# A change to a kernel

A Trainium2 kernel in raw Bass for eight cores. Each change is traced through the code before it is run; then its result is given, and at the end why.

## The inputs

From the reference program:

~~~python
kernel_name = 'mk_adaln_d1_jaxref_1024_30a9f1'
~~~

The reference program's inputs, by name, type and shape, before any split over the cores:

~~~text
L0_attn_x: float32 [8, 4096, 1024]
L0_attn_ln1_w: float32 [1024]
L0_attn_ln1_b: float32 [1024]
L0_attn_q_w: float32 [1024, 1024]
L0_attn_q_b: float32 [1024]
L0_attn_k_w: float32 [1024, 1024]
L0_attn_k_b: float32 [1024]
L0_attn_v_w: float32 [1024, 1024]
L0_attn_v_b: float32 [1024]
L0_attn_o_w: float32 [1024, 1024]
L0_attn_o_b: float32 [1024]
L0_attn_ln2_w: float32 [1024]
L0_attn_ln2_b: float32 [1024]
L0_attn_fc_w: float32 [4096, 1024]
L0_attn_fc_b: float32 [4096]
L0_attn_proj_w: float32 [1024, 4096]
L0_attn_proj_b: float32 [1024]
L0_ffn_w_gate: float32 [4096, 1024]
L0_ffn_w_up: float32 [4096, 1024]
L0_ffn_w_down: float32 [1024, 4096]
L0_c: float32 [8, 1024]
L0_wmod: float32 [1024, 6144]
~~~

## The kernel

This version passes the check below. Parts that the changes do not touch are left out, as marked.

~~~python
import numpy as np
import ml_dtypes
from contextlib import ExitStack
import concourse.bass as bass
import concourse.mybir as mybir
from concourse.bass_utils import run_bass_kernel_spmd
F32 = mybir.dt.float32
BF16 = mybir.dt.bfloat16
F16 = mybir.dt.float16
FP8 = mybir.dt.float8e4
I32 = mybir.dt.int32
I8 = mybir.dt.int8
# ... lines 13 to 21 left out
CX = 256
def build_nc(ttot=TTOT):
    NX = ttot // CX
    NP = NX
    NT = ttot // 128
# ... lines 27 to 186 left out
    TR = P[3][:, :].bitcast(BF16)
    XB = [P[0], P[1], P[2]]
    SA, SB, NUM, DEN = P[4], P[5], P[6], P[7]
# ... lines 190 to 192 left out
    UB = [P[1], P[2]]
# ... lines 194 to 241 left out
    s_s = sem("s_s")
# ... lines 243 to 266 left out
            if kind == "kq":
                xadd(("kq", c, n), kq_act, 16 * c + 2 * n + 2)
            elif kind == "v":
                xadd(("v", c, n), v_out, 4 * c + n + 1)
            elif c >= 2:
                xadd(("o", c - 2, n), o_out, 4 * (c - 2) + n + 1)
        if c == CM:
            for n in range(4):
                xadd(("m", 0, n), mod_ev, n + 1)
    OAFTER = (4, 6, 8, 10)
    for u in range(16):
        xadd(("f", 0, u), gelu_out, 2 * u + 2)
        if u in OAFTER:
            n = OAFTER.index(u)
            xadd(("o", NX - 2, n), o_out, 4 * (NX - 2) + n + 1)
    for n in range(4):
        xadd(("o", NX - 1, n), o_out, 4 * (NX - 1) + n + 1)
    puse = []
    pidx = {}
    P0B = [P[4], P[5], P[6], P[7]]
    p0free = [(at_mask, 8 * NX), (at_mask, 8 * NX), (at_num, 4 * NX), (at_rec, 4 * NX)]
    for c in range(1, NP):
        for u in range(16):
            pidx[("f", c, u)] = len(puse)
            puse.append((gelu_out, 32 * c + 2 * u + 2))
        for u in range(4):
            pidx[("p", c, u)] = len(puse)
            puse.append((pj_t, 4 * c + u + 1))
    xlast = [max(u for u in range(len(xuse)) if u % 3 == b) for b in range(3)]
    pfirst = [(pj_t, u + 1) for u in range(3)] + [xuse[u] for u in xlast]
    FCORD = list(range(16)) + list(range(24, 32)) + list(range(16, 24))
    PJPART = (0, 2, 3, 1)
    def hbt(c, j):
        return hb[(c % 4) * 2 + j]
    def x2_stored(c, j):
        return x2_st[2 * (c % 2) + j], 16 * (c // 2 + 1)
    bg = [[] for _ in range(NP)]
    stats = [("stat", w, b) for w in range(3) for b in range(64)]
# ... lines 305 to 318 stand in the diff
    def share(steps, chunks, room):
        done = 0
        for k, c in enumerate(chunks):
            upto = len(steps) * sum(room[:k + 1]) // sum(room)
            bg[c].extend(steps[done:upto])
            done = upto
    share(stats, list(range(CS + 1)), [5] + [10] * CS)
    tch = list(range(CS + 1, CT + 1))
    share(tern, tch, [6 if c in MODC else 10 for c in tch])
    bgflat = [st for c in range(NP) for st in bg[c]]
    bgbase = [0]
    for c in range(NP):
        bgbase.append(bgbase[-1] + len(bg[c]))
    nterns = {}
    tcount = 0
    for q, st in enumerate(bgflat):
        if st[0] == "tern":
            nterns[q] = tcount
            tcount += 1
    def tern_slot(n):
        return n % 4 if n < NFIRST else n % 8
    def g_group(b):
        r, cc = b // 8, b % 8
        return 4 * (r % 4) + cc % 4, 2 * (r // 4) + cc // 4
    stored = [0] * 8
    n_store = []
    last_in = {}
    tern_free = []
    g_slots = {}
    for n in range(192):
        w, b = tern[n][1:]
        sl = tern_slot(n)
        free = []
        if sl in last_in:
            w0, b0 = tern[last_in[sl]][1:]
            if w0 or g_group(b0)[1] != 1:
                free.append((w8_st[sl], 16 * stored[sl]))
            if w0 == 0:
# ... lines 357 to 403 left out
    with nc.Block() as block:
        @block.sync
        def _(s):
# ... lines 407 to 563 left out
                if kind == "tern" and w == 0 and g_group(b)[1] == 3:
                    m = g_group(b)[0]
                    s.wait_ge(t_sum, 4 * m + 4)
                    for x in range(4):
                        s.dma_start(out=scr_g7[m % 4, :, GT1 + x, m // 4, :], in_=tt[x][:]
                                    ).then_inc(tt_st, 16)
            def bg_loads(qs):
                for q in qs:
                    if q >= 3:
                        s.wait_ge(prep_used, q - 2)
                    s.dma_start(out=prep[q % 3][:], in_=bg_src(bgflat[q])
                                ).then_inc(prep_in[q % 3], 16)
                    if q >= 3:
                        bg_store(q - 3)
                    if q >= 4:
                        g_store(q - 4)
            def x1_load(i):
                s.wait_ge(x1_st[i % 2], 16 * (i // 2 + 1))
                if i < 4:
                    last = (2 * NP - 2) % 4
                    s.wait_ge(pj_out, 4 * NP if i in (last, last + 1) else 4 * (NP - 1))
                else:
                    s.wait_ge(f_xq, i - 3)
                s.dma_start(out=x1r[i % 4][:], in_=scr_x1[128 * i:128 * (i + 1), :]
                            ).then_inc(x2_in[i % 4], 16)
            def x1_again(i):
                if i < 4:
                    s.wait_ge(f_xq, NT - 3 + i)
                else:
                    s.wait_ge(out_st[i % 4], 32 * (i // 4))
                s.dma_start(out=x1r[i % 4][:], in_=scr_x1[128 * i:128 * (i + 1), :]
                            ).then_inc(x2_in[i % 4], 16)
            def a_load(i, x):
                tile = 2 * i + x // 2
                s.wait_ge(pt_st[x % 2], 16 * (tile + 1))
                if i == 0:
                    s.wait_ge(f_u, 8 * NT - 12 + 4 * (x // 2))
                elif i == 1:
# ... lines 602 to 607 stand in the diff
                parts = bg_parts(c)
                if c > 0 and c + 1 < NP:
                    x2_load(2 * (c + 1))
                    x2_load(2 * (c + 1) + 1)
                for j in range(2):
                    if c > 0:
                        s.wait_ge(x1_st[j], 16 * c)
                    else:
                        s.wait_ge(*x2_stored(NX - 1, j))
                    s.dma_start(out=xp[j][:], in_=xtile(2 * c + j)).then_inc(xp_in[j], 16)
# ... lines 618 to 623 stand in the diff
                        g_store(q)
                    s.wait_ge(row_st, 64)
                    for sl in range(8):
                        s.wait_ge(w8_st[sl], 16 * stored[sl])
                    s.wait_ge(tt_st, 64 * 16)
# ... lines 629 to 636 stand in the diff
                            s.dma_start(out=Uw[:, 2 * j + h, :, :], in_=scr_u8[j + 4 * h]
                                        ).then_inc(w_in[j], 16)
                    s.wait_ge(fc_mm, 32 * NP)
                    for j in range(2):
                        s.dma_start(out=G7[:, j], in_=scr_g7[j]).then_inc(w_in[j], 16)
                for pi in range(2, 6):
                    bg_loads(parts[pi])
                    for m in range(2):
                        if c == MODC[m] + 1 and pi == 5:
                            s.wait_ge(mod_fix, 17 + m)
                            s.dma_start(out=scr_mod[m:m + 1, :], in_=acc[0:1, :]
                                        ).then_inc(row_st, 16)
                    if pi % 2 == 1:
                        j = (pi - 2) // 2
                        i = 2 * c + j
# ... lines 652 to 657 stand in the diff
            def pt_store(tile, half):
                s.wait_ge(f_pT, 4 * tile + 2 * half + 2)
                s.dma_start(out=scr_p[tile, half], in_=pT[half][:]).then_inc(pt_st[half], 16)
            def dq_load(m):
                if m > 0:
                    s.wait_ge(t_sum, 64 + 4 * m)
                s.dma_start(out=dq[:], in_=scr_dq[:, m]).then_inc(dq_in, 16)
            def dt_store(m):
                s.wait_ge(t_sum, 64 + 4 * m + 4)
                s.dma_start(out=scr_dt[:, m], in_=dt[:]).then_inc(tt_st, 16)
            def d_load(g, group):
                if g == 0:
                    s.wait_ge(tt_st, TT0 + 16 * 16)
                s.wait_ge(g_p, 7 * (group + 1))
                for dst, src in (((DB11, scr_dq[:, :, 0, :]),),
                                 ((DT2, scr_dt[:, :, 1, :]), (DB21, scr_dq[:, :, 2, :])),
# ... lines 674 to 681 stand in the diff
                sums = DM0 <= i < DM0 + 8
                m = 2 * (i - DM0)
                if last:
                    for j in range(4):
                        x1_again(j)
                if sums:
                    dq_load(m)
                if last:
                    a_load(0, 0)
                    a_load(0, 1)
                    d_load(0, 4 * i)
                if i > 0:
                    pt_store(2 * i - 2, 0)
                if sums:
                    dt_store(m)
                    dq_load(m + 1)
                if i > 0:
                    pt_store(2 * i - 2, 1)
                if last:
                    a_load(0, 2)
                    a_load(0, 3)
                    d_load(1, 4 * i + 1)
                if i > 0:
                    pt_store(2 * i - 1, 0)
                if more:
                    x1_load(2 * i + 4)
                if last:
                    d_load(2, 4 * i + 2)
                if i > 0:
                    pt_store(2 * i - 1, 1)
                if more:
                    x1_load(2 * i + 5)
                if sums:
                    dt_store(m + 1)
                if last:
                    d_load(3, 4 * i + 3)
            for x in range(4):
                a_load(1, x)
# ... lines 720 to 727 left out
            for i in range(NT // 2):
                more = i + 2 < NT // 2
                if more:
# ... lines 731 to 733 left out
                if more:
# ... lines 735 to 737 left out
                if more:
# ... lines 739 to 741 left out
                if more:
# ... lines 743 to 884 left out
        def _(t):
            t.wait_ge(silu_done, 1)
            mb = [P[0], P[1], P[2], P[4]]
            for kc in range(KC):
                t.wait_ge(wm_in[kc % 3], 16 * (kc // 3 + 1))
                for n in range(4):
                    mm = t.matmul(out=mb[n][:], lhsT=siluc[:, kc:kc + 1].broadcast_to((128, 128)),
                                  rhs=wm[kc % 3][:, 512 * n:512 * (n + 1)],
                                  start=(kc == 0), stop=(kc == KC - 1))
                mm.then_inc(wm_used, 1)
            def tr_half(src, r):
                for kc in range(4 * r, 4 * r + 4):
                    o = (kc % 4) * CX
                    for j in range(2):
                        mm = t.transpose(out=TR[:, o + 128 * j:o + 128 * j + 128],
                                         in_=src[j][:, 128 * kc:128 * (kc + 1)],
                                         identity=ident[:])
                return mm
# ... lines 903 to 922 left out
            def attn_S(a):
# ... lines 924 to 929 left out
                for gi in range(4):
                    g = 4 * st + gi
                    for th, bank, done in ((0, SA, at_SA), (1, SB, at_SB)):
                        mm = t.matmul(out=bank[:, 128 * gi:128 * (gi + 1)],
# ... lines 934 to 936 left out
                        if gi == 3:
                            mm.then_inc(done, 1)
            def attn_ND(a):
# ... lines 940 to 953 left out
                for gi in range(4):
                    for th, smx in ((0, s0), (1, s1)):
                        mm = t.matmul(out=NUM[64 * th:64 * th + 64, 128 * gi:128 * (gi + 1)],
                                      lhsT=Vg[:, 16 * th + 4 * st + gi, :],
                                      rhs=smx[:, 128 * gi:128 * (gi + 1)], start=True, stop=True)
                mm.then_inc(at_nd, 1)
# ... lines 960 to 964 left out
            def o_use(c, n):
# ... lines 966 to 969 left out
                for kc in range(KC):
                    mm = t.matmul(out=bank[:], lhsT=amid[c % 2][:, kc, 128 * j:128 * (j + 1)],
                                  rhs=Wo[:, kc, 512 * hf:512 * (hf + 1)],
                                  start=(kc == 0), stop=(kc == KC - 1))
                mm.then_inc(o_mm, 1)
            def fc_use(c, u, bank):
                xt = xn2T[c % 2]
                for b in range(2):
                    oc = FCORD[2 * u + b]
# ... lines 979 to 986 left out
                    for kc in range(KC):
                        mm = t.matmul(out=bank[:, CX * b:CX * b + CX],
                                      lhsT=Wt[:, kc, f0:f0 + 128], rhs=xt[:, kc, :],
                                      start=(kc == 0), stop=(kc == KC - 1))
                    mm.then_inc(fc_mm, 1)
            for c in range(NX):
# ... lines 993 to 996 left out
                for sl, kind in enumerate(slots(c)):
# ... lines 998 to 1004 left out
                    if kind == "kq":
# ... lines 1006 to 1011 left out
                        for b in range(2):
                            fb = 2 * (n % 4) + b
                            for kc in range(KC):
                                if sl == 0 and b == 0 and kc == 4:
                                    t.wait_ge(ev_out, 8 * c + 8)
                                mm = t.matmul(out=bank[:, CX * b:CX * b + CX],
# ... lines 1018 to 1020 left out
                            mm.then_inc(kq_mm, 1)
                    elif kind == "v":
# ... lines 1023 to 1026 left out
                        for kc in range(KC):
                            mm = t.matmul(out=bank[:], lhsT=xt[:, kc, 128 * j:128 * (j + 1)],
                                          rhs=Wv[:, kc, 512 * hf:512 * (hf + 1)],
                                          start=(kc == 0), stop=(kc == KC - 1))
                        mm.then_inc(v_mm, 1)
# ... lines 1032 to 1076 left out
            def pj_mms(c, u, bank, kcs, first, last):
                j, n = u // 2, u % 2
                for kc in kcs:
                    mm = t.matmul(out=bank[:], lhsT=hid[:, (kc + 16) % 32, 128 * j:128 * (j + 1)],
                                  rhs=PJ[:, kc, 512 * n:512 * (n + 1)],
                                  start=(kc == first), stop=(kc == last))
                return mm
            t.wait_ge(gelu_out, 32)
            for k, r in enumerate(PJPART):
                t.wait_ge(pj_in[r], 16)
                if k == 1:
                    for n in range(4):
                        o_use(NX - 1, n)
                for u in range(4):
                    if k == 0:
                        t.wait_ge(*p0free[u])
                    mm = pj_mms(0, u, P0B[u], range(8 * r, 8 * r + 8), 0, 15)
                    if k == 3:
                        mm.then_inc(pj_mm, 1)
                        if u in (0, 2):
                            tr_p(1, u // 2)
            for c in range(1, NP):
                t.wait_ge(pev_out, 8 * c + 8)
                for u in range(16):
                    fc_use(c, u, pbank("f", c, u))
                    if c == CS + 1 and u == 9:
                        t.wait_ge(sum_step, 1)
                        t.matmul(out=P[7][:, 0:3], lhsT=onecol[:].broadcast_to((128, 128)),
                                 rhs=ptot[:], start=True, stop=True).then_inc(sum_mm, 1)
                for u in range(4):
                    for m in range(2):
                        if c == MODC[m] + 1 and u % 2 == 0:
                            if u == 0:
                                t.wait_ge(acc_step, 16 * (m + 1))
                            else:
                                t.wait_ge(mod_ev, 2 * m + 5)
                            t.matmul(out=P[7][:], lhsT=onecol[:].broadcast_to((128, 128)),
                                     rhs=acc[:, 256 * u:256 * u + 512], start=True, stop=True
                                     ).then_inc(mod_mm, 1)
                    bank = pbank("p", c, u)
                    if u == 0:
                        for q in range(8):
                            t.wait_ge(gelu_out, 32 * c + 4 * q + 4)
# ... lines 1120 to 1129 stand in the diff
                    if u < 2 and c + 1 < NP:
                        tr_p(c + 1, u)
            def tr_act(tile, half):
                hh = 2 * tile + half
                i, y = tile // 2, tile % 2
                t.wait_ge(f_pq, 8 * i + max(PQ[y, 2 * half], PQ[y, 2 * half + 1]))
                if i == NT // 2 - 1:
                    bank = LASTB[2 * y + half]
                    if 2 * y + half == 1:
                        t.wait_ge(pev_out, 8 * NP + NT)
                    elif y == 1:
                        t.wait_ge(f_p, 8 * NT)
                else:
                    bank = P[7]
                if hh == 0:
                    t.wait_ge(mod_ev, 8)
                else:
                    t.wait_ge(f_pT, 2 * hh)
                tr_pairs(bank, 0, pqb[y], 2 * half)
                tr_pairs(bank, 512, pqb[y], 2 * half + 1).then_inc(f_tp, 1)
            def g_product(bank, lhs, j, x, first=True):
                for r in range(4):
                    mm = t.matmul(out=bank[:], lhsT=lhs[:, r, :], rhs=G7[:, j, x, r, :],
                                  start=(first and r == 0), stop=(r == 3),
                                  skip_group_check=not first)
                mm.then_inc(g_p, 1)
            X, V, Z, W = WB[0]
            for i in range(NT // 2):
                XA, XB2 = XAB[i % 2]
                S1, S2, S3, S4 = S4x[i % 2]
                A11, A12, A22 = XA[:, 0:4, :], XA[:, 4:8, :], XB2[:, 4:8, :]
                more = i + 1 < NT // 2
                for j in range(4):
                    k = 4 * i + j
                    if j == 0:
                        t.wait_ge(pev_out, 8 * NP + 2 * i + 2)
                    if i == 0:
                        t.wait_ge(w_in[j], 48)
# ... lines 1168 to 1170 left out
                    if i > 0 and j == 1:
                        tr_act(2 * i - 2, 0)
                    elif i > 0 and j == 3:
                        tr_act(2 * i - 1, 1)
                    if j == 0:
                        t.wait_ge(s_s, 4 * i + 2)
# ... lines 1177 to 1184 left out
                    if j == 0:
                        t.wait_ge(s_s, 4 * i + 3)
# ... lines 1187 to 1193 left out
                    if j == 0:
                        t.wait_ge(s_s, 4 * i + 4)
# ... lines 1196 to 1199 left out
                    if i > 0 and j == 2:
                        tr_act(2 * i - 1, 0)
                    for y in range(4):
                        l = 4 * k + y
                        if l >= 2:
                            t.wait_ge(f_p, l - 1)
                        else:
                            t.wait_ge(pj_t, 4 * NP - 1 + l)
                        for kc in range(KC):
                            mm = t.matmul(out=UB[l % 2][:], lhsT=(XA, XB2)[y // 2][:, kc, :],
                                          rhs=Uw[:, 2 * j + y % 2, kc, :],
                                          start=(kc == 0), stop=(kc == KC - 1))
                        mm.then_inc(f_u, 1)
                        if more and j == 3 and y == 0:
                            tr_xq(2 * i + 2)
                            tr_xq(2 * i + 3)
                        if i > 0 and j == 1 and y == 1:
                            tr_act(2 * i - 2, 1)
            def product(bank, lhs, rhs, first=True):
                for m in range(16):
                    mm = t.matmul(out=bank[:], lhsT=lhs[:, m, :], rhs=rhs[:, m, :],
                                  start=(first and m == 0), stop=(m == 15),
                                  skip_group_check=not first)
                mm.then_inc(g_p, 1)
            for i in range(NT // 2):
                b = i % 2
                n = 64 * (i // 2 + 1)
                A11, A12, S3, A22, S1, S2, S4 = Ap[b]
                X, V, Z, W = WB[b]
                t.wait_ge(a_in[b], n)
                if i == 0:
                    t.wait_ge(w_in[0], 48 + 16)
                    t.wait_ge(f_sg, 4 * NG - 3)
                elif i == 1:
                    t.wait_ge(f_p, 8 * NT)
                    t.wait_ge(f_pT, 4 * NT)
                else:
                    t.wait_ge(f_y, 4 * (i - 2) + 1)
                product(X, A11, DB11)
                t.wait_ge(s_s, 2 * NT + 4 * i + 3)
                if i == 0:
                    t.wait_ge(w_in[1], 48 + 32)
                    t.wait_ge(f_c, 4 * NG - 1)
# ... lines 1243 to 1253 stand in the diff
                    t.wait_ge(f_c, 4 * NG + 3 * (i - 2) + 1)
                product(W, S1, DT1)
                if i == 0:
                    t.wait_ge(f_c, 4 * NG)
                    tr_act(NT - 2, 1)
                elif i >= 2:
                    t.wait_ge(f_c, 4 * NG + 3 * (i - 2) + 3)
# ... lines 1261 to 1272 stand in the diff
        def _(v):
            v.memset(ones64[:], 1.0)
            v.memset(onecol[:], 1.0)
            v.memset(epsc[:], EPS)
            v.memset(halfc[:], -0.5).then_inc(init_done, 1)
            def ln_stats(i):
                c, j = i // 2, i % 2
                v.wait_ge(x_in[j], 16 * (c + 1))
                if c > 0:
                    v.wait_ge(ln_ag2, 2 * (c - 1) + j + 1)
                v.bn_stats(out=sts[j][:, 0, :], in_=xr[j][:, 0:512])
                v.bn_stats(out=sts[j][:, 1, :], in_=xr[j][:, 512:1024]).then_inc(ln_st, 1)
            def ln_aggr(i):
                j = i % 2
                v.wait_ge(ln_st, i + 1)
                if i >= 2:
                    v.wait_ge(ln_rs, i - 1)
                    v.wait_ge(ln_t, i - 1)
                v.bn_aggr(out=mv[j][:], in_=sts[j][:]).then_inc(ln_ag, 1)
            def ln_center(i):
                c, j = i // 2, i % 2
                if c >= 4:
                    v.wait_ge(*x2_stored(c - 4, j))
                v.wait_ge(ln_ag, i + 1)
                v.scalar_tensor_tensor(out=hbt(c, j)[:], in0=xr[j][:], scalar=mv[j][:, 0:1],
                                       in1=g1[:], op0=ALU.subtract, op1=ALU.mult
                                       ).then_inc(ln_t, 1)
            def ln_scale(i):
                c, j = i // 2, i % 2
                v.wait_ge(ln_rs, i + 1)
                v.wait_ge(ln_t, i + 1)
                v.scalar_tensor_tensor(out=hbt(c, j)[:], in0=hbt(c, j)[:], scalar=rs[j][:],
                                       in1=sa[:], op0=ALU.mult, op1=ALU.add).then_inc(ln_h, 1)
            def ln_stats2(i):
                c, j = i // 2, i % 2
                v.wait_ge(ln_h, i + 1)
                v.bn_stats(out=sts[j][:, 0, :], in_=hbt(c, j)[:, 0:512])
                v.bn_stats(out=sts[j][:, 1, :], in_=hbt(c, j)[:, 512:1024]).then_inc(ln_st2, 1)
# ... lines 1311 to 1597 left out
            def bg_step(q):
# ... lines 1599 to 1621 left out
                else:
# ... lines 1623 to 1629 left out
                    if n == NFIRST:
# ... lines 1631 to 1668 left out
            def y_stats(tl):
                y = tl % 2
                xs = x1r[tl % 4]
                v.wait_ge(x2_in[tl % 4], 8 * NP + 16 * (tl // 4 + 1))
                if tl >= 2:
                    v.wait_ge(ln_ag, LN0 + tl - 1)
                v.bn_stats(out=yst[y][:, 0, :], in_=xs[:, 0:512])
                v.bn_stats(out=yst[y][:, 1, :], in_=xs[:, 512:1024]).then_inc(ln_st, 1)
# ... lines 1677 to 1690 left out
            def y_max(tl):
                y = tl % 2
                v.wait_ge(y_h, 2 * tl + 2)
                if tl >= 2:
                    v.wait_ge(f_sc, 6 * (tl - 1))
                v.tensor_reduce(out=fm_[y][:], in_=x1r[tl % 4][:], axis=AX, op=ALU.max,
                                apply_absolute_value=True).then_inc(f_sc, 1)
            def y_factors(tl):
                y = tl % 2
                v.wait_ge(f_sc, 6 * tl + 1)
                v.tensor_scalar(out=fm_[y][:], in0=fm_[y][:], scalar1=1e-5, scalar2=None, op0=ALU.max
                                ).then_inc(f_sc, 1)
                v.wait_ge(f_sc, 6 * tl + 2)
                v.reciprocal(out=fr_[y][:], in_=fm_[y][:]).then_inc(f_sc, 1)
                v.tensor_scalar(out=gs[:, tl:tl + 1], in0=fm_[y][:], scalar1=mw[:, 0:1],
                                scalar2=1.0 / 127.0, op0=ALU.mult, op1=ALU.mult).then_inc(f_sc, 1)
                v.tensor_scalar(out=us[:, tl:tl + 1], in0=fm_[y][:], scalar1=mw[:, 1:2],
                                scalar2=1.0 / 127.0, op0=ALU.mult, op1=ALU.mult).then_inc(f_sc, 1)
                v.wait_ge(f_sc, 6 * tl + 3)
                if tl >= 2:
                    v.wait_ge(f_xq, tl - 1)
                v.tensor_scalar(out=fs_[y][:], in0=fr_[y][:], scalar1=127.0, scalar2=None,
                                op0=ALU.mult).then_inc(f_sc, 1)
            def x_sum(i, x):
                XA, XB2 = XAB[i % 2]
                S1, S2, S3, S4 = S4x[i % 2]
                if x == 0:
# ... lines 1718 to 1722 left out
                    v.tensor_tensor(out=S1[:], in0=XB2[:, 0:4, :], in1=XB2[:, 4:8, :], op=ALU.add
                                    ).then_inc(s_s, 1)
                elif x == 1:
                    v.wait_ge(s_s, 4 * i + 1)
                    v.tensor_tensor(out=S2[:], in0=S1[:], in1=XA[:, 0:4, :], op=ALU.subtract
                                    ).then_inc(s_s, 1)
                elif x == 2:
                    v.tensor_tensor(out=S3[:], in0=XA[:, 0:4, :], in1=XB2[:, 0:4, :],
                                    op=ALU.subtract).then_inc(s_s, 1)
                else:
                    v.wait_ge(s_s, 4 * i + 2)
                    v.tensor_tensor(out=S4[:], in0=XA[:, 4:8, :], in1=S2[:], op=ALU.subtract
                                    ).then_inc(s_s, 1)
            for c in range(NP):
                parts = bg_parts(c)
                i0, i1 = 2 * (c + 1), 2 * (c + 1) + 1
                nxt = c + 1 < NP
                if c == 0:
                    x2_pb(0)
                    x2_pb(1)
                else:
                    if nxt:
                        p_obias(i0)
                        p_obias(i1)
                        p_stats(i0)
                        p_stats(i1)
                        p_aggr(i0)
                        p_aggr(i1)
                    for q in parts[0]:
                        bg_step(q)
                    if nxt:
                        p_nbias(i0)
                        p_nbias(i1)
                    for q in parts[1]:
                        bg_step(q)
                    if c == CS + 1:
                        v.wait_ge(sum_mm, 1)
                        v.tensor_scalar(out=mw[:], in0=P[7][:, 0:3], scalar1=1.0 / float(D * INNER),
                                        scalar2=1e-5, op0=ALU.mult, op1=ALU.max
                                        ).then_inc(sum_step, 1)
                        v.wait_ge(sum_step, 2)
                        v.reciprocal(out=rw[:], in_=mw[:]).then_inc(sum_step, 1)
                        v.wait_ge(sum_step, 3)
                if nxt:
                    x2_pb(i0)
                    x2_pb(i1)
                else:
                    for step in (y_stats, y_aggr, y_nbias):
                        step(0)
                        step(1)
                for u in range(4):
# ... lines 1774 to 1787 stand in the diff
                    v.wait_ge(prep_used, bgbase[c + 1])
                    v.tensor_reduce(out=ptot[:], in_=psums[:, :].rearrange("p (w b) -> p w b", w=3),
                                    axis=AX, op=ALU.add).then_inc(sum_step, 1)
            def e_sum(k):
                v.wait_ge(g_p, 7 * k + 2)
                v.wait_ge(f_e, 2 * k + 1)
                v.tensor_tensor(out=gE[k % 2][:], in0=WB[0][1][:], in1=gE[k % 2][:], op=ALU.add
                                ).then_inc(f_c, 1)
            def h_sum(k):
                v.wait_ge(g_p, 7 * k + 4)
                v.wait_ge(f_c, 4 * k + 1)
                if k > 0:
                    v.wait_ge(f_po, 2 * k)
                v.tensor_tensor(out=gH[:], in0=WB[0][2][:], in1=gE[k % 2][:], op=ALU.add
                                ).then_inc(f_c, 1)
            def c12_sum(k):
                v.wait_ge(g_p, 7 * k + 6)
                v.wait_ge(f_po, 2 * k + 1)
                v.tensor_tensor(out=gK[:], in0=WB[0][1][:], in1=gK[:], op=ALU.add
                                ).then_inc(f_c, 1)
            def c21_sum(k):
                v.wait_ge(g_p, 7 * k + 7)
                v.wait_ge(f_c, 4 * k + 2)
                v.wait_ge(f_po, 2 * k + 1)
                v.tensor_tensor(out=gE[k % 2][:], in0=WB[0][2][:], in1=gH[:], op=ALU.add
                                ).then_inc(f_c, 1)
            def p_block(k, y):
                i, n = k // 4, k % 4 + 4 * (y % 2)
                l = 4 * k + y
                v.wait_ge(f_sg, l + 1)
                v.wait_ge(f_u, l + 1)
                if i > 0:
                    v.wait_ge(f_pq, 8 * (i - 1) + PQ[y // 2, n // 2])
                if k == 0:
                    v.wait_ge(pj_mm, 4 * NP)
                v.tensor_tensor(out=pb_[y // 2][:, 512 * n:512 * (n + 1)],
                                in0=(gS, gK, gE[k % 2], gF)[y][:], in1=UB[l % 2][:], op=ALU.mult
                                ).then_inc(f_p, 1)
# ... lines 1826 to 1849 left out
            def a_sum(i, x):
                A11, A12, A21, A22, S1, S2, S4 = Ap[i % 2]
                if x == 0:
# ... lines 1853 to 1859 left out
                    v.tensor_tensor(out=S1[:], in0=A21[:], in1=A22[:], op=ALU.add
                                    ).then_inc(s_s, 1)
                elif x == 1:
                    v.tensor_tensor(out=A21[:], in0=A11[:], in1=A21[:], op=ALU.subtract
                                    ).then_inc(s_s, 1)
                elif x == 2:
                    v.wait_ge(s_s, 2 * NT + 4 * i + 1)
                    if i >= 2:
                        v.wait_ge(g_p, w_after(i - 2, 6))
                    v.tensor_tensor(out=S2[:], in0=S1[:], in1=A11[:], op=ALU.subtract
                                    ).then_inc(s_s, 1)
                else:
                    v.wait_ge(s_s, 2 * NT + 4 * i + 3)
# ... lines 1873 to 1876 left out
                    v.tensor_tensor(out=S4[:], in0=A12[:], in1=S2[:], op=ALU.subtract
                                    ).then_inc(s_s, 1)
# ... lines 1879 to 1895 left out
                v.wait_ge(g_p, w_after(i, 2))
                d_out(4 * i + 1, X, 2 * i, 0)
                v.wait_ge(g_p, w_after(i, 5))
                v.wait_ge(w_u, 3 * i + 1)
                v.tensor_tensor(out=u4[:], in0=W[:], in1=u2[:], op=ALU.add).then_inc(w_u, 1)
                v.wait_ge(g_p, w_after(i, 7))
                v.tensor_tensor(out=u3[:], in0=Z[:], in1=u2[:], op=ALU.add).then_inc(w_u, 1)
                v.wait_ge(w_u, 3 * i + 3)
                v.tensor_tensor(out=ct[:], in0=W[:], in1=u3[:], op=ALU.add).then_inc(f_c, 1)
                v.wait_ge(f_c, 4 * NG + 3 * i + 1)
                d_out(4 * i + 2, ct, 2 * i + 1, 1)
                if i + 1 < NT // 2:
                    for x in range(4):
                        a_sum(i + 1, x)
                v.wait_ge(g_p, w_after(i, 3))
                v.wait_ge(w_u, 3 * i + 2)
                v.tensor_tensor(out=ct[:], in0=V[:], in1=u4[:], op=ALU.add).then_inc(f_c, 1)
                v.wait_ge(f_c, 4 * NG + 3 * i + 2)
                d_out(4 * i + 3, ct, 2 * i, 1)
                v.wait_ge(g_p, w_after(i, 4))
                v.tensor_tensor(out=ct[:], in0=Z[:], in1=u3[:], op=ALU.add).then_inc(f_c, 1)
                v.wait_ge(f_c, 4 * NG + 3 * i + 3)
                d_out(4 * i + 4, ct, 2 * i + 1, 0)
            for i in range(NT // 2):
                k = 4 * i
                ta, tb = 2 * i + 2, 2 * i + 3
                more = i + 1 < NT // 2
                e_sum(k)
                if i > 0:
                    p_block(k - 1, 3)
                    p_max(k - 1, 2)
                h_sum(k)
                if i > 0:
                    p_max(k - 1, 3)
                c12_sum(k)
                c21_sum(k)
                if i > 0:
                    p_scale(2 * i - 1)
# ... lines 1934 to 1945 stand in the diff
                if more:
                    y_aggr(ta)
                    y_aggr(tb)
                c12_sum(k + 1)
                c21_sum(k + 1)
                p_block(k + 1, 0)
                p_max(k + 1, 0)
                if more:
                    y_nbias(ta)
                    y_nbias(tb)
                for y in range(1, 4):
                    p_block(k + 1, y)
                    p_max(k + 1, y)
                e_sum(k + 2)
                h_sum(k + 2)
                if more:
                    y_max(ta)
                c12_sum(k + 2)
                c21_sum(k + 2)
                if more:
                    y_factors(ta)
                for y in range(4):
                    p_block(k + 2, y)
                    p_max(k + 2, y)
                e_sum(k + 3)
                if more:
                    y_max(tb)
                h_sum(k + 3)
                if more:
                    y_factors(tb)
                c12_sum(k + 3)
                c21_sum(k + 3)
                for y in range(2):
                    p_block(k + 3, y)
                    p_max(k + 3, y)
                p_scale(2 * i)
                if more:
                    x_sum(i + 1, 0)
# ... lines 1984 to 1998 left out
        def _(a):
            a.wait_ge(cfm_in, 16)
            a.preload_act_table_set("silu_and_others")
# ... lines 2002 to 2059 left out
            a.preload_act_table_set("natural_log_exp_and_others")
# ... lines 2061 to 2099 left out
            a.preload_act_table_set("gelu_and_others")
            for c in range(NP):
                for u in range(16):
# ... lines 2103 to 2110 left out
                    for b in range(2):
                        oc = FCORD[2 * u + b]
# ... lines 2113 to 2158 left out
                a.activation(out=gF[:], in_=WB[0][3][:], func=AF.Identity).then_inc(f_e, 1)
            def silu11(k):
                a.wait_ge(g_p, 7 * k + 5)
                if k > 0:
                    a.wait_ge(f_p, 4 * k - 3)
                a.activation(out=gS[:], in_=WB[0][0][:], func=AF.Silu,
                             scale=gs[:, k // 4 * 2:k // 4 * 2 + 1]).then_inc(f_sg, 1)
            def silu_in(k, y):
                buf = (None, gK, gE[k % 2], gF)[y]
                if y == 1:
                    a.wait_ge(f_c, 4 * k + 3)
                elif y == 2:
                    a.wait_ge(f_c, 4 * k + 4)
                else:
                    a.wait_ge(f_po, 2 * k + 2)
                tl = k // 4 * 2 + y // 2
                a.activation(out=buf[:], in_=buf[:], func=AF.Silu, scale=gs[:, tl:tl + 1]
                             ).then_inc(f_sg, 1)
            def quant(tl, q):
                i, y = tl // 2, tl % 2
                a.wait_ge(f_M, 6 * tl + 6)
                if i > 0:
                    a.wait_ge(f_tp, 2 * (tl - 2) + q // 2 + 1)
                else:
                    a.wait_ge(x1_st[y], 16 * NP)
                a.activation(out=pqb[y][:, 1024 * q:1024 * (q + 1)],
                             in_=pb_[y][:, 1024 * q:1024 * (q + 1)], func=AF.Identity,
                             scale=pfac[y][:]).then_inc(f_pq, 1)
            def pT_part(tl, half, h):
                a.wait_ge(f_tp, 2 * tl + half + 1)
                if tl > 0:
                    a.wait_ge(pt_st[half], 16 * tl)
                else:
                    a.wait_ge(pj_out, 4 * NP)
                bank = P[7] if tl < NT - 2 else LASTB[2 * (tl % 2) + half]
                unpack(pT[half][:, 8 * h:8 * h + 8, :], bank, 256 * h).then_inc(f_pT, 1)
            def e1_copy(i):
                a.wait_ge(g_p, w_after(i, 1))
# ... lines 2197 to 2209 stand in the diff
                for j in range(4):
                    k = 4 * i + j
                    x_copy(k)
                    if i > 0:
                        if j == 0:
                            quant(ta - 2, 2)
                        else:
                            pT_part(*((ta - 2, 0), (ta - 2, 1), (tb - 2, 1))[j - 1], 0)
                    w_copy(k)
                    if i > 0:
                        if j == 0:
                            quant(ta - 2, 1)
                        else:
                            pT_part(*((ta - 2, 0), (ta - 2, 1), (tb - 2, 1))[j - 1], 1)
                    silu11(k)
                    if more and j == 3:
                        xq_tile(tb + 2)
                    for y in range(1, 4):
                        silu_in(k, y)
                    if i > 0 and j == 0:
                        quant(tb - 2, 0)
                        quant(tb - 2, 2)
                        quant(ta - 2, 3)
                    if j == 1:
                        if i > 0:
                            quant(tb - 2, 1)
                        if more:
                            xh_tile(ta + 2)
                            xh_tile(tb + 2)
                        if i > 0:
                            quant(tb - 2, 3)
                    if j == 2:
                        if i > 0:
                            pT_part(tb - 2, 0, 0)
                            pT_part(tb - 2, 0, 1)
                        if more:
                            xq_tile(ta + 2)
                    if j == 3:
                        if more:
                            xqT_tile(ta + 2)
                            xqT_tile(tb + 2)
                        quant(ta, 0)
# ... lines 2252 to 2299 left out
~~~

## The check

Each version is built for the chip and then run in the instruction-level simulator with its race detector on. The run must end, and the outputs must be finite and agree with the reference within bounds. A version can fail by a data race, a semaphore race, a deadlock, NaN or inf, wrong values, a read of memory that it has not written, or a refusal by the build. The simulator fills memory that was never written with NaN and refuses most reads of bytes that still belong to an earlier tile.

## Change 1, to the kernel above

~~~diff
--- before.py
+++ after.py
@@ -305,14 +305,14 @@
     ud = [("tern", w, b) for w in (1, 2) for b in range(64)]
     gq = [("tern", 0, 8 * (r + 4 * (y // 2)) + cc + 4 * (y % 2))
           for r in range(4) for cc in range(4) for y in range(4)]
-    NFIRST = 85
+    NFIRST = 74
     tern = ud[:NFIRST]
     rest = ud[NFIRST:]
     for m in range(16):
         tern += gq[4 * m:4 * m + 4]
         tern += rest[len(rest) * m // 16:len(rest) * (m + 1) // 16]
     CT = NP - 2
-    CS = (CT + 1) * 7 // 16
+    CS = (CT + 1) * 6 // 16
     MODC = [CS + 1, CS + 3]
     for m in range(2):
         bg[MODC[m]].extend([("mod", m + 1, kc * 2 + hf) for kc in range(8) for hf in range(2)])
@@ -602,6 +602,8 @@
                     s.wait_ge(f_pq, 4 * NT - 2)
                 else:
                     s.wait_ge(g_p, w_after(i - 2, (1, 2, 7, 4)[x]))
+                    if i == 2 and x == 1:
+                        s.wait_ge(s_s, 2 * NT + 4)
                 s.dma_start(out=Ap[i % 2][x][:], in_=scr_p[tile, x % 2]
                             ).then_inc(a_in[i % 2], 16)
             for c in range(NP):
@@ -618,6 +620,8 @@
                 bg_loads(parts[0])
                 bg_loads(parts[1])
                 if c == NP - 1:
+                    x1_load(0)
+                    x1_load(1)
                     for q in range(len(bgflat) - 4, len(bgflat)):
                         if q >= len(bgflat) - 3:
                             bg_store(q)
@@ -629,8 +633,6 @@
                     for t, r in ((sbt, 0), (cb1, 1), (gbt, 2)):
                         s.dma_start(out=t[:], in_=scr_mod[r:r + 1, :].partition_broadcast(128)
                                     ).then_inc(fb_in, 16)
-                    x1_load(0)
-                    x1_load(1)
                     s.wait_ge(fc_mm, 32 * (NP - 1) + 16)
                     for j in range(4):
                         for h in range(2):
@@ -652,6 +654,8 @@
                         s.wait_ge(pj_out, 4 * c + 2 * j + 2)
                         s.dma_start(out=scr_x1[128 * i:128 * (i + 1), :], in_=xp[j][:]
                                     ).then_inc(x1_st[j], 16)
+            x1_load(2)
+            x1_load(3)
             s.wait_ge(pj_mm, 4 * NP)
             for j in range(2, 4):
                 s.dma_start(out=G7[:, j], in_=scr_g7[j]).then_inc(w_in[j], 16)
@@ -674,8 +678,6 @@
                                  ((DT1, scr_dt[:, :, 0, :]), (DT3, scr_dt[:, :, 2, :])),
                                  ((DB22, scr_dq[:, :, 3, :]), (DT4, scr_dt[:, :, 3, :])))[g]:
                     s.dma_start(out=dst[:], in_=src).then_inc(w_in[g], 16)
-            x1_load(2)
-            x1_load(3)
             for i in range(NT // 2):
                 last = i == NT // 2 - 1
                 more = 2 * i + 4 < NT
@@ -1120,10 +1122,10 @@
                             mm = pj_mms(c, u, bank, FCORD[4 * q:4 * q + 4], FCORD[0], FCORD[31])
                     else:
                         if c == NP - 1 and u == 2:
-                            pj_mms(c, u, bank, FCORD[:24], FCORD[0], FCORD[31])
+                            pj_mms(c, u, bank, FCORD[:8], FCORD[0], FCORD[31])
                             tr_xq(0)
                             tr_xq(1)
-                            mm = pj_mms(c, u, bank, FCORD[24:], FCORD[0], FCORD[31])
+                            mm = pj_mms(c, u, bank, FCORD[8:], FCORD[0], FCORD[31])
                         else:
                             mm = pj_mms(c, u, bank, FCORD, FCORD[0], FCORD[31])
                     mm.then_inc(pj_mm, 1)
@@ -1243,11 +1245,10 @@
                 elif i >= 2:
                     t.wait_ge(f_c, 4 * NG + 3 * (i - 2) + 2)
                 product(V, S2, DT2)
-                if i == 0:
-                    tr_act(NT - 2, 0)
                 t.wait_ge(f_e, 2 * NG + i + 1)
                 product(X, A12, DB21, first=False)
                 if i == 0:
+                    tr_act(NT - 2, 0)
                     t.wait_ge(w_in[2], 48 + 32)
                     t.wait_ge(f_e, 2 * NG)
                 elif i >= 2:
@@ -1261,12 +1262,11 @@
                 product(Z, S3, DT3)
                 if i == 0:
                     tr_act(NT - 1, 0)
+                    tr_act(NT - 1, 1)
                     t.wait_ge(w_in[3], 48 + 32)
                 t.wait_ge(s_s, 2 * NT + 4 * i + 4)
                 t.wait_ge(w_u, 3 * i + 1)
                 product(V, S4, DB22)
-                if i == 0:
-                    tr_act(NT - 1, 1)
                 t.wait_ge(w_u, 3 * i + 3)
                 product(Z, A22, DT4)
         @block.vector
@@ -1774,14 +1774,16 @@
                     for m in range(2):
                         if c == MODC[m] + 1 and u % 2 == 0:
                             mod_finish(m + 1, u // 2)
+                    if c == NP - 1 and u == 0:
+                        y_max(0)
+                        y_factors(0)
                     pj_evac(c, u)
                     for q in parts[2 + u]:
                         bg_step(q)
                     if c == NP - 1 and u == 0:
-                        for tl in range(2):
-                            y_max(tl)
-                            y_factors(tl)
-                    if c == NP - 1 and u == 2:
+                        y_max(1)
+                        y_factors(1)
+                    if c == NP - 1 and u == 1:
                         for x in range(4):
                             x_sum(0, x)
                 if c == CS:
@@ -1934,12 +1936,14 @@
                 for y in range(2):
                     p_block(k, y)
                     p_max(k, y)
-                if more:
+                if more and i > 0:
                     y_stats(ta)
                 for y in range(2, 4):
                     p_block(k, y)
                     p_max(k, y)
                 e_sum(k + 1)
+                if i == 0:
+                    y_stats(ta)
                 if more:
                     y_stats(tb)
                 h_sum(k + 1)
@@ -2197,13 +2201,13 @@
                 if i > 0:
                     a.wait_ge(w_u, 3 * i - 2)
                 a.activation(out=e1[:], in_=WB[i % 2][0][:], func=AF.Identity).then_inc(f_e, 1)
-            a.preload_act_table_set("silu_and_others")
             xh_tile(0)
             xh_tile(1)
             xq_tile(0)
             xq_tile(1)
             xqT_tile(0)
             xqT_tile(1)
+            a.preload_act_table_set("silu_and_others")
             for i in range(NT // 2):
                 ta, tb = 2 * i, 2 * i + 1
                 more = i + 1 < NT // 2
~~~

### Trace

1. Hunks in order.
- `NFIRST` 85 to 74 and `CS` factor 7 to 6: order of `tern`, `tern_slot`, `MODC`, `share`.
- `a_load(2, 1)`: extra wait `s_s >= 2*NT+4` before the write of `Ap[0][1]`.
- `x1_load(0)`, `x1_load(1)`: moved ahead of the final stores and the `row_st`, `w8_st`, `tt_st` waits.
- `x1_load(2)`, `x1_load(3)`: moved ahead of `pj_mm` and the G7 loads for j=2,3.
- Last chunk, u=2: `tr_xq(0)` and `tr_xq(1)` come after 8 contraction steps, not 24.
- Down-phase i=0: `tr_act(NT-2,0)` after the A12 product; `tr_act(NT-1,1)` before the S4 product.
- Vector: `y_max(0)`/`y_factors(0)` before `pj_evac(NP-1,0)`; `x_sum(0,*)` after u=1; `y_stats(2)` after `e_sum(1)`.
- Scalar: the silu table preload after `xqT_tile(1)`.

2. Sizes. TTOT is in a left-out line. `UB` uses P[1], P[2] with waits `pj_t 4*NP-1+l`, so the last two projections must sit there. `pfirst` has six entries, so there appear to be six banks. With NP=16, index 14*20+16+2 = 298, 298 % 6 = 4, and the next is 5, which fits. NP=16, NT=32 is the working value.

3. Background schedule. `CT` = 14. `CS` was 15*7//16 = 6 and becomes 15*6//16 = 5. `MODC` goes from [7, 9] to [6, 8]. `tch` is 6..14, with room 6 at chunks 6 and 8 and 10 elsewhere: total 82. Through chunk 9 the room is 6+10+6+10 = 32, and 192*32//82 = 74. So n=74 opens chunk 10. The old values gave 192*32//72 = 85 at the start of chunk 11, one after `MODC[1]+1` = 10. Now chunk 10 is one after `MODC[1]+1` = 9, so the alignment is kept. `rest` has 54 entries and the slices by `len(rest) * m // 16` cover it: 64+74+54 = 192.

4. Are slots 4-7 reached too early? n=74 and 75 take slots 2 and 3; n=76 is the first in slot 4. The waits for reuse come from `last_in`, computed over the same list. `if n == NFIRST:` precedes the first use; its body is left out. The other lines (`c == CS`, `CS + 1`, `MODC[m] + 1`) move together: `ptot` after chunk 5, `sum_mm` in chunk 6, rows stored in chunks 7 and 9. No printed constant is tied to 85.

5. `x1_load(0)` earlier. It waits on `x1_st[0]` 16 and, since `last` = 30 % 4 = 2, on `pj_out >= 60`. The `xp` loads of chunk 15 have already waited `x1_st[j] >= 240`, whose stores waited `pj_out` up to 60. So it does not block, and it does not rely on the removed neighbours for its own ordering. `x2_in[0]` reaches 8*NP from the x2 loads and then +16, and `y_stats(0)` waits for exactly that. Does an earlier x2 wait share this increment? The x2 tile 28 belongs to chunk 14, finished at `pj_out` 60. Closed as far as printed.

6. `x1_load(2)` now sits before G7[2..3]. It waits `pj_out >= 64`, so the vector engine must finish `pj_evac(15,3)` without those G7 halves. The first use of G7 j=2 is in the gate phase, behind `w_in[2]`. No loop arises. `pj_mm >= 64` still precedes the G7 writes.

7. Vector order in chunk 15. `y_max(0)` needs `y_h >= 2`, which `xh_tile(0)` should feed after the last gelu. The printed parts of that path do not need `pj_evac(15,0)`. The tensor engine's bank waits need none of the four evacuations to go through u=0..3: with six banks, indices 296..299 follow f uses 10..13, freed by `gelu_out`. `y_factors(1)` after `pj_evac(0)` feeds `fs_[1]`, then `f_xq`, then `tr_xq(1)` inside u=2. `f_sc` keeps its order: six for tile 0, then six for tile 1.

8. `x_sum(0,*)` before `pj_evac(2)`. Its inputs are `XAB[0]`, filled after `tr_xq`, which sits in u=2 after 8 steps. Does u=2 wait for `pj_evac(2)`? No, by step 7. Should the hidden wait in `x_sum` or `xqT_tile` name `pj_mm` 64, u=3 also runs without it. A hidden wait on `pj_t` 63 would hang, but nothing printed shows one.

9. The split projection. `FCORD[:8]` and `FCORD[8:]` cover all 32 steps once; start is at `FCORD[0]`, stop at `FCORD[31]`. The interleaved transposes presumably go to `TR` in P[3]; the accumulation bank is index 4, P[1]. By the Trainium skill a clearing matmul affects only its own bank, so the partial sum survives if the banks differ, as they had to with the old split.

10. `y_stats(2)` after `e_sum(1)`. `e_sum(1)` waits `g_p >= 9` and `f_e >= 3`, fed by the k=1 products and the scalar copies, none of which needs tile 2's statistics. `ln_st` still counts ta, then tb, before `y_aggr`. With i=0, `more` is true, so the missing test changes nothing.

11. Moved `tr_act(NT-2,0)`. The tensor engine now waits `f_e >= 2*NG+1` (`e1_copy(0)`) first. `e1_copy(0)` needs only `w_after(0, 1)`, the A11 product. A hang would need the scalar engine to place `pT_part(NT-2,0,*)` ahead of `e1_copy(0)`; that tail is left out. The bank is `LASTB[0]`, with no extra wait at y=0, half=0, and a later use is no earlier conflict.

12. Moved `tr_act(NT-1,1)`. Its `f_p >= 8*NT` was already waited by `tr_act(NT-1,0)`. New before the S4 product: `f_pq` for the second half and `f_pT >= 4*NT-2`, that is, `pT_part(NT-1,0)`. That needs `f_tp` of `tr_act(NT-1,0)` and `pt_st[0]` of tile NT-2, both earlier. No S4 result is in that printed chain.

13. What ordering was lost? Before, `tr_act(NT-1,1)` followed the wait `s_s >= 2*NT+4`, so a final `f_pT` implied that the vector engine had read A12 for S4 (`in0=A12[:]`). Now it does not, and `a_load(2,1)` overwrites `Ap[0][1]` = A12, waiting otherwise only for an old `pt_st` count and for the A12 product. The added `s.wait_ge(s_s, 2 * NT + 4)` restores exactly this. For x=0, A11's last vector read is S2, `s_s` 2*NT+3, waited before `product(V, S2, DT2)` and so still ahead of every moved transpose. x=2 and x=3 wait for labels 7 and 4. `s_s` is vector-only and monotonic, so the wait is sound.

14. Table preload. The Trainium skill says cheap functions such as identity and copy are in every set, so the early tiles may run under the gelu set if they use those; the function in `xh_tile` is left out. In the gate phase Silu first runs after the moved preload.

15. Weighing. No printed line yields a certain fault. The riskiest new access is the DMA into `Ap[0][1]` against the S4 read, closed by the added `s_s` wait. The residual risk is a hang through unseen scalar-tail order or unseen waits in `x_sum`. The forecast is a pass.

Verdict before the run: it passes the check (chance of passing: 80 in 100).

### Result

The version passed the check. It also gave the right result on a Trainium2 chip.

## Why change 1 passed

A near version failed with a data race:

~~~text
RaceCondition: Single-core race (core 0)
WRITE(Ap0_1_174) without proper synchronization with prior op READ(Ap0_1_174) which is DVE instruction #3179, but this WRITE is only synchronized with DVE instructions through #3178. The current op is SDMA packets on HWDGE queue of SP (qSPDynamicHW) engines 0,1,2,3,4,5,6,7,8,9,10,11,12,13,14,15 (#1301 on engine 0).
Prior Instruction I-32497 : DVE TensorTensor out=[dt.float16@Ap0_6_179_set:[[2048, 128], [1, 2048]]] in=[dt.float16@Ap0_1_174_set:[[2048, 128], [1, 2048]], dt.float16@Ap0_5_178_set:[[2048, 128], [1, 2048]]] op=AluOpType.subtract  update:S[s_s]++1
[cut]
~~~

From that version to this one:

~~~diff
--- before.py
+++ after.py
@@ -603,4 +603,6 @@
                 else:
                     s.wait_ge(g_p, w_after(i - 2, (1, 2, 7, 4)[x]))
+                    if i == 2 and x == 1:
+                        s.wait_ge(s_s, 2 * NT + 4)
                 s.dma_start(out=Ap[i % 2][x][:], in_=scr_p[tile, x % 2]
                             ).then_inc(a_in[i % 2], 16)
~~~

It holds because the one reuse that the near version's message reports as open, the reload of `Ap[0][1]` (A12 of tile pair 0), now has a wait of its own. The vector engine reads it in `v.tensor_tensor(out=S4[:], in0=A12[:], in1=S2[:], op=ALU.subtract`, the fourth `s_s` increment after `2 * NT`. `a_load(2, 1)` otherwise waits for an old `pt_st` count and for `w_after(0, 2)`, the A12 product, and that product does not depend on S4.

In the earlier kernel `tr_act(NT - 1, 1)` stood after `t.wait_ge(s_s, 2 * NT + 4 * i + 4)`. Its result let the last `pt_store` proceed, which likely precedes `a_load(2, ...)` on SP (the lines between are left out). The change moves that transpose ahead of the wait, so the implied order goes.

The near version lacks only `s.wait_ge(s_s, 2 * NT + 4)`. Its message names the SP DMA's write of Ap0_1 against the DVE subtract that reads Ap0_1 and Ap0_5 (S2), writes Ap0_6 (S4) and updates `s_s`, with the write ordered only through the previous DVE instruction. The deciding rule, from code and message, is that a DMA write over bytes whose last reader is another engine's compute instruction needs a wait reached after that reader. The version also gave the right result on the chip; no chip run of the near version is shown.

The trace in hindsight. Step 13 decided it: it names the A12 read for S4, the lost order through the moved transpose, and the added `s_s` wait, and the near version's message confirms that pair. The counts recheck: 74 and 85 at their chunk starts, 298 % 6 = 4, and `2 * NT + 4` as the S4 increment. Step 13 leans on the SP order ahead of `a_load(2, ...)`, which is left out. Steps 2 (TTOT), 4 (`n == NFIRST` body), 8 (`x_sum` waits), 9 (`tr_xq` bank), 11 (scalar tail) and 14 (`xh_tile`) also rest on left-out lines or a guess. The pass settles the hang doubts of steps 8 and 11 in the simulator, and the right chip result shows no harm there.

To carry over. When a transpose moves ahead of a semaphore wait, list every buffer reload that was ordered only through that transpose's result, and check that each reload waits for the buffer's last reader on every engine, not just for the matmul that consumes it.
